# A change to a kernel

A Trainium2 kernel in raw Bass. Each change is traced through the code before it is run; then its result is given, and at the end why.

## The inputs

From the reference program:

~~~python
kernel_name = 'mk_seq_preln_d2_jaxref_r4_fa5cc8'
~~~

The reference program's inputs, by name, type and shape:

~~~text
L0_attn_hidden_states: float32 [16, 512, 256]
L0_attn_w_q: float32 [256, 256]
L0_attn_w_k: float32 [256, 256]
L0_attn_w_v: float32 [256, 256]
L0_attn_w_o: float32 [256, 256]
L0_ffn_fast_b: float32 [16, 16]
L0_ffn_w_fc: float32 [1024, 256]
L0_ffn_w_proj: float32 [256, 1024]
L0_ffn_u: float32 [1024, 16]
L0_ffn_v: float32 [16, 256]
L0_ffn_gate: float32 []
L1_attn_qkv_w: float32 [768, 256]
L1_attn_qkv_b: float32 [768]
L1_attn_out_w: float32 [256, 256]
L1_attn_out_b: float32 [256]
L1_ffn_W_in: float32 [2040, 256]
L1_ffn_b_in: float32 [2040]
L1_ffn_W_out: float32 [256, 2040]
~~~

## The kernel

This version passes the check below. Parts that the changes do not touch are left out, as marked.

~~~python
import concourse.bass as bass
from concourse import mybir
from contextlib import ExitStack
import numpy as np
F32 = mybir.dt.float32
F16 = mybir.dt.float16
ACT = mybir.ActivationFunctionType
ALU = mybir.AluOpType
AX = mybir.AxisListType
P = 128
B, S, D = 16, 512, 256
T = S // P
KD = D // P
H = 16
HD = D // H
HH = P // HD
G = 4
NG = H // G
QSCALE = HD ** -0.5
BLK = 256
F0 = 1024
M0 = F0 // P
PAR, DEPTH = 8, 7
NODES = 2 ** (DEPTH + 1) - 1
INNER = 2 ** DEPTH - 1
LEAVES = NODES - INNER
EPS = 1e-5
RANK = 16
HI, LO = 0, 1
QPART = [HI, HI, LO]
KPART = [HI, LO, HI]
SLOTS = len(QPART)
WS = 64.0
MROW = 96
NMR = 3 * (S // BLK)
KROWS = MROW + NMR
PAIR = 2
PAIRS = B // PAIR
PHASES = 8
ATT = {0: 0, 1: 1, 4: 2, 5: 3}
NATT = len(ATT)
UPD = 6
UNITS = PAIR * M0
TREES = PAIR * PAR
LEAD = {0: 5, 1: 6, 4: 5, 5: 6}
AHEAD = 15
NORM_AT = {11: 0, 12: 1, 13: 2, 15: 3}
LAST_MAX = H - 1 - LEAD[0]
T_AT, QK0_AT, V_AT, QK1_AT = LAST_MAX + 1, LAST_MAX + 2, LAST_MAX + 3, H - 1
def build(nc, t, out):
    ctx = ExitStack()
    with ctx:
        def sb(name, shape, dt=F32):
            return ctx.enter_context(nc.sbuf_tensor(name, shape, dt))
        def sem(name):
            return ctx.enter_context(nc.semaphore(name))
        x = [sb(f"x{q}", [P, T, D]) for q in range(PAIR)]
        h = sb("h", [P, T, D])
        hT = [sb(f"hT{i}", [P, 2, KD, S], F16) for i in range(PAIR)]
        wq = [sb(f"wq{l}", [P, 2, KD, D], F16) for l in range(2)]
        wk = [sb(f"wk{l}", [P, 2, KD, D], F16) for l in range(2)]
        wv = [sb(f"wv{l}", [P, 2, KD, D], F16) for l in range(2)]
        wo = [sb(f"wo{l}", [P, 2, KD, D], F16) for l in range(2)]
        wfc = sb("wfc", [P, 2, KD, F0], F16)
        wpt = sb("wpt", [P, M0, D], F16)
        sclb = sb("sclb", [P, D])
        win = sb("win", [P, 2, KD, PAR, NODES], F16)
        wout = sb("wout", [P, 2, PAR, 2, D], F16)
        bqk = sb("bqk", [P, 4])
        bv = sb("bv", [P, 1, D])
        bo = sb("bo", [P, D])
        bin_ = sb("bin_", [P, PAR, 2])
        binw = sb("binw", [P, PAR, 2])
        anc = sb("anc", [INNER, NODES], F16)
        thr = sb("thr", [P, 2])
        idf = sb("idf", [P, P])
        idb = sb("idb", [P, P], F16)
        gate = sb("gate", [P, 1])
        qst = sb("qst", [P, H, S], F16)
        kst = sb("kst", [P, H, S], F16)
        qk = sb("qk", [P, 2, S])
        parts = sb("parts", [P, 2, 4, S], F16)
        vn = sb("vn", [P, 2, T, H, 2 * HD])
        probs = sb("probs", [P, 2, T, G, S])
        oT = sb("oT", [P, NG, S])
        nmax = sb("nmax", [P, 2, T, 2, 2])
        nres = sb("nres", [P, 2, T, 2, 2])
        npart = sb("npart", [P, 2, T, 3, 2, 2], F16)
        nrow = sb("nrow", [2 * NMR, 2, S], F16)
        rden = sb("rden", [P, T, H])
        stats = sb("stats", [P, T, 6])
        mean = sb("mean", [P, T])
        dif = sb("dif", [P, T])
        vpe = sb("vpe", [P, T])
        rstd = sb("rstd", [P, T])
        mhalf = sb("mhalf", [P, T])
        zero = sb("zero", [P, T, 2, 2])
        pr = probs[:].rearrange("p a b c s -> p (a b c) s")
        rr = pr[:, 0:4, :]
        r2 = pr[:, 4:8, :]
        rhi = pr[:, 8:12, :].bitcast(F16).rearrange("p a (b s) -> p (a b) s", b=2)
        rlo = pr[:, 12:16, :].bitcast(F16).rearrange("p a (b s) -> p (a b) s", b=2)
        scaled = pr[:, 16:17, :].rearrange("p a s -> p (a s)")
        actv = pr[:, 0:4, :].rearrange("p (a b) s -> p a b s", a=2)
        masked = pr[:, 4:8, :].rearrange("p (a b) s -> p a b s", a=2)
        mhi = pr[:, 8:10, :].bitcast(F16).rearrange("p a (b s) -> p a b s", b=2)
        mlo = pr[:, 10:12, :].bitcast(F16).rearrange("p a (b s) -> p a b s", b=2)
        dec = pr[:, 12:13, :].bitcast(F16).rearrange("p o (a s) -> p (o a) s", a=2)
        def flat(lo, hi):
            return pr[:, lo:hi, :].rearrange("p a s -> p (a s)")
        wabs, tgt, tlt, scl, hlf, nhl = flat(0, 4), flat(4, 8), flat(8, 12), flat(12, 14), flat(14, 16), flat(16, 18)
        fbs, uTs, vs, g1 = flat(18, 19)[0:RANK, 0:RANK], flat(19, 21)[0:RANK], flat(21, 22)[0:RANK, 0:D], flat(22, 24)[0:RANK]
        raw_attn = flat(24, 32).rearrange("p (w k n) -> p w k n", w=8, k=KD)
        raw_fc = oT[:].rearrange("p a s -> p (a s)").rearrange("p (k n) -> p k n", k=KD)
        raw_in = qst[:].rearrange("p a s -> p (a s)").bitcast(F32)[:, 0:KD * PAR * NODES].rearrange("p (k n) -> p k n", k=KD)
        raw_out = kst[:].rearrange("p a s -> p (a s)").bitcast(F32).rearrange("p (a l e) -> p a l e", a=PAR, l=2)
        raw_pr = vn[:].rearrange("p a t h d -> p (a t h d)")[:, 0:M0 * D].rearrange("p (k n) -> p k n", k=M0)
        onesf, onesp = h[:, 0, 0:P], h[:, 1, 0:P]
        ps = ctx.enter_context(nc.psum_tensor("ps", [P, 8, S], F32))
        bank = [ps[:, i, :] for i in range(8)]
        w_in = sem("w_in")
        abs_done = sem("abs_done")
        mean_ps = sem("mean_ps")
        tern = sem("tern")
        g1_ps = sem("g1_ps")
        g1_sb = sem("g1_sb")
        low_ps = sem("low_ps")
        ones_set = sem("ones_set")
        pool_set = sem("pool_set")
        w_hi = sem("w_hi")
        w_lo = sem("w_lo")
        stack_zero = sem("stack_zero")
        krows_in = sem("krows_in")
        x_in = [sem(f"x_in{q}") for q in range(PAIR)]
        ln_stats = sem("ln_stats")
        ln_mv = sem("ln_mv")
        ln_rstd = sem("ln_rstd")
        ln_h = sem("ln_h")
        hT_ps = sem("hT_ps")
        hT_hi = sem("hT_hi")
        hT_lo = sem("hT_lo")
        xb_done = sem("xb_done")
        qk_ps = sem("qk_ps")
        v_ps = sem("v_ps")
        qk_sb = sem("qk_sb")
        qk_hi = sem("qk_hi")
        qk_lo = sem("qk_lo")
        v_sb = sem("v_sb")
        stack = [sem("stack0"), sem("stack1")]
        max_ps = sem("max_ps")
        max_rd = sem("max_rd")
        msplit = sem("msplit")
        mrow_ps = sem("mrow_ps")
        mrow_sb = sem("mrow_sb")
        mstack = [sem("mstack0"), sem("mstack1")]
        exp_ps = sem("exp_ps")
        exp_rd = sem("exp_rd")
        pv_step = sem("pv_step")
        oT_sb = sem("oT_sb")
        nat_ps = sem("nat_ps")
        rden_sb = sem("rden_sb")
        attn_sb = sem("attn_sb")
        aT_ps = sem("aT_ps")
        aT_hi = sem("aT_hi")
        aT_lo = sem("aT_lo")
        proj_ps = sem("proj_ps")
        acc_ps = sem("acc_ps")
        x_upd = sem("x_upd")
        fc_ps = sem("fc_ps")
        relu_rd = sem("relu_rd")
        sq = sem("sq")
        sq_hi = sem("sq_hi")
        sq_lo = sem("sq_lo")
        scl_mul = sem("scl_mul")
        vn_set = sem("vn_set")
        lg_ps = sem("lg_ps")
# ... lines 177 to 200 left out
        ALL_IN = 16 * (len(loads) - PAIR)
# ... lines 202 to 208 left out
        TERN = 17
        def head_at(ph, i):
            return bank[(2 if ph in (0, PHASES - 1) else 0) + i]
        def max_at(ph, e, tt):
            if ph % 2 == 0 and e < LEAD[ph]:
                return bank[tt % 2]
            return bank[(0, 1, 7)[(e % 2 * (T + 1) + tt) % 3]]
        def mrow_at(ph, p):
            if p == H // 2 - 1:
                return bank[7].bitcast(F16)
            return bank[2 + p if ph % 2 == 0 and p < 2 else 1].bitcast(F16)
        HID = [m if m < 2 else 2 + m % 2 for m in range(UNITS)]
        def tree_summed(eng, b, a, leaf):
            if a % PAR == PAR - 1 and leaf == 1:
                eng.wait_ge(acc_ps, b * (4 * T) + (3 + a // PAR) * T)
            else:
                eng.wait_ge(out_used, b * (PAIR * (2 * PAR - 1)) + (2 * a + leaf + 1 - a // PAR))
# ... lines 226 to 233 left out
            def load(b, q, wrap):
                sp.wait_ge(y_out[q], b * 16 + 16)
                sp.dma_start(x[q][:], t["x"][bass.ds(wrap * PAIR + q, 1)].rearrange("o (t p) d -> p (o t) d", p=P)).then_inc(x_in[q], 16)
            def stack_up(m):
                for hf in range(2):
                    for part in (HI, LO):
                        for c, (dst, slots) in enumerate(((qst, QPART), (kst, KPART))):
                            sp.wait_ge((qk_hi, qk_lo)[part], m * 4 + (2 * hf + c + 1))
                            for s in range(SLOTS):
                                if slots[s] == part:
                                    sp.dma_start(dst[s * HD:(s + 1) * HD, hf * HH:(hf + 1) * HH, :],
                                                 parts[:, part, 2 * hf + c, :]).then_inc(stack[hf], 16)
# ... lines 246 to 263 left out
        def _(pool):
# ... lines 265 to 268 left out
            def rstd_of(b, ph):
                pool.wait_ge(ln_mv, (b * PHASES + ph) * 7 + 7)
                nc.gpsimd.tensor_tensor(rstd[:], vpe[:], mhalf[:], ALU.pow).then_inc(ln_rstd, 1)
            def qk_low(n, c):
                pool.wait_ge(qk_sb, n * 4 + (c + 1))
                nc.gpsimd.tensor_tensor(parts[:, LO, c, :], qk[:, c % 2, :], parts[:, HI, c, :], ALU.subtract).then_inc(qk_lo, 1)
# ... lines 275 to 304 left out
            with pool.Fori(0, PAIRS) as b:
# ... lines 306 to 308 left out
                for m in range(UNITS):
                    pool.wait_ge(relu_rd, b * UNITS + (m + 1))
                    if m >= 4:
                        pool.wait_ge(sq_lo, b * UNITS + (m - 3))
                    nc.gpsimd.tensor_tensor(r2[:, m % 4, :], rr[:, m % 4, :], rr[:, m % 4, :], ALU.mult).then_inc(sq, 1)
                    if m == M0 + 3:
                        rstd_of(b, 4)
# ... lines 316 to 341 left out
        def _(act):
# ... lines 343 to 348 left out
            for i, (raw, hi, lo) in enumerate(w_parts):
                if i == len(w_parts) - 1:
                    act.wait_ge(tern, TERN)
                nc.scalar.activation(hi, raw, ACT.Copy, scale=WS).then_inc(w_hi, 1)
            def hT_high(b, ph):
                for k in range(KD):
                    act.wait_ge(hT_ps, (b * PHASES + ph) * KD + (k + 1))
                    nc.scalar.activation(hT[ph % 2][:, HI, k, :], head_at(ph, k), ACT.Copy).then_inc(hT_hi, 1)
            def qk_read(b, ph, c):
                n, l = b * NATT + ATT[ph], ph // 4
                act.wait_ge(qk_ps, n * 4 + (c + 1))
                scale = (1.0 if c % 2 else QSCALE) / WS
                bias = bqk[:, c:c + 1] if l else 0.0
                nc.scalar.activation(parts[:, HI, c, :], head_at(ph, c % 2), ACT.Identity, scale=scale, bias=bias).then_inc(qk_hi, 1)
                if c >= 2:
                    act.wait_ge(qk_lo, n * 4 + (c - 1))
                nc.scalar.activation(qk[:, c % 2, :], head_at(ph, c % 2), ACT.Identity, scale=scale, bias=bias).then_inc(qk_sb, 1)
            def values(b, ph):
                n = b * NATT + ATT[ph]
                for j in range(2):
                    act.wait_ge(v_ps, n * 2 + (j + 1))
                    nc.scalar.activation(vn[:, ph % 2, 2 * j:2 * j + 2, :, 0:HD].rearrange("p t a d -> p (t a) d"),
                                         head_at(ph, j).rearrange("p (a d) -> p a d", d=HD), ACT.Copy, scale=1.0 / WS).then_inc(v_sb, 2)
            def mrow_read(b, ph, p):
                n = b * NATT + ATT[ph]
                act.wait_ge(mrow_ps, n * (H // 2) + (p + 1))
                if p >= 2:
                    act.wait_ge(mstack[p % 2], n * (4 * 16) + 16 * (p // 2))
                nc.scalar.activation(nrow[:, p % 2, :], mrow_at(ph, p)[0:2 * NMR, 0:S], ACT.Copy).then_inc(mrow_sb, 1)
            def attention(b, ph):
                n = b * NATT + ATT[ph]
                for s in range(H + G + 1):
                    p = (s + LEAD[ph] - 1) // 2 - 1
                    if (s + LEAD[ph]) % 2 == 1 and p < H // 2:
                        mrow_read(b, ph, p)
                    if s == T_AT + 1:
                        hT_high(b, ph + 1)
                    if ph + 1 in ATT:
                        for c in {QK0_AT + 1: (0, 1), QK1_AT + 1: (2, 3)}.get(s, ()):
                            qk_read(b, ph + 1, c)
                        if s == V_AT + 1 and ph == 0:
                            values(b, ph + 1)
                        if s == AHEAD + 3:
                            mrow_read(b, ph + 1, 0)
                    if s % G == 0 and s >= 2 * G:
                        g = s // G - 2
                        act.wait_ge(pv_step, n * (4 * NG) + 4 * (g + 1))
                        nc.scalar.activation(oT[:, g, :], bank[6], ACT.Copy).then_inc(oT_sb, 1)
                    for hf in range(2):
                        if s < H:
                            g = s // G
                            if s % G == 0 and hf == 0 and g >= 2:
                                act.wait_ge(pv_step, n * (4 * NG) + 4 * (g - 1))
                            act.wait_ge(exp_ps, n * (2 * H) + (2 * s + hf + 1))
                            nc.scalar.activation(probs[:, g % 2, 2 * hf:2 * hf + 2, s % G, :],
                                                 ps[:, 2 + 2 * hf:4 + 2 * hf, :], ACT.Exp).then_inc(exp_rd, 1)
                if ph + 1 in ATT:
                    mrow_read(b, ph + 1, 1)
                for k in range(KD):
                    act.wait_ge(aT_ps, n * KD + (k + 1))
                    nc.scalar.activation(hT[ph % 2][:, HI, k, :], bank[2 + k], ACT.Copy).then_inc(aT_hi, 1)
            def send(b, q):
                act.wait_ge(y_sb, b * (PAIR * T) + (q + 1) * T)
                act.dma_start(out[bass.ds(b * PAIR + q, 1)].rearrange("o (t p) d -> p (o t) d", p=P), x[q][:]).then_inc(y_out[q], 16)
            hT_high(0, 0)
            qk_read(0, 0, 0)
            qk_read(0, 0, 1)
            values(0, 0)
            qk_read(0, 0, 2)
            qk_read(0, 0, 3)
            mrow_read(0, 0, 0)
            with act.Fori(0, PAIRS) as b:
                attention(b, 0)
                attention(b, 1)
                def square_high(m):
                    act.wait_ge(sq, b * UNITS + (m + 1))
                    nc.scalar.activation(rhi[:, m % M0, :], r2[:, m % 4, :], ACT.Copy).then_inc(sq_hi, 1)
                for m in range(UNITS):
                    act.wait_ge(fc_ps, b * UNITS + (m + 1))
                    if m >= 4:
                        act.wait_ge(sq, b * UNITS + (m - 3))
                    nc.scalar.activation(rr[:, m % 4, :], bank[HID[m]], ACT.Relu, scale=1.0 / WS).then_inc(relu_rd, 1)
                    if m >= 2:
                        square_high(m - 2)
                    if m == 3:
                        hT_high(b, 3)
                    if m == M0 + 4:
                        hT_high(b, 4)
                    if m == M0 + 5:
                        qk_read(b, 4, 0)
                        qk_read(b, 4, 1)
                square_high(UNITS - 2)
                square_high(UNITS - 1)
                qk_read(b, 4, 2)
                qk_read(b, 4, 3)
                mrow_read(b, 4, 0)
                attention(b, 4)
                attention(b, 5)
                for a in range(TREES):
                    for leaf, rows in ((1, LEAVES), (0, INNER)):
                        if leaf:
                            act.wait_ge(lg_ps, b * (2 * TREES) + (2 * a + 2))
                            if a >= 2:
                                act.wait_ge(masked_sb, b * (2 * TREES) + 2 * (a - 1))
                        else:
                            act.wait_ge(dec_sb, b * TREES + (a + 1))
                        nc.scalar.activation(actv[0:rows, a % 2, leaf, :], bank[leaf][0:rows], ACT.Silu, scale=1.0 / WS,
                                             bias=bin_[0:rows, a % PAR, leaf:leaf + 1]).then_inc(lg_act, 1)
                    if a == PAR - 1:
                        hT_high(b, 7)
                    if a == PAR + 2:
                        send(b, 0)
                    if a == TREES - 4:
                        hT_high(b + 1, 0)
                    if a == TREES - 3:
                        qk_read(b + 1, 0, 0)
                        qk_read(b + 1, 0, 1)
                    if a == TREES - 2:
                        values(b + 1, 0)
                    if a == TREES - 1:
                        qk_read(b + 1, 0, 2)
                        qk_read(b + 1, 0, 3)
                    for leaf, rows in ((0, INNER), (1, LEAVES)):
                        act.wait_ge(masked_sb, b * (2 * TREES) + (2 * a + leaf + 1))
                        if a >= 2:
                            tree_summed(act, b, a - 2, leaf)
                        nc.scalar.activation(mhi[0:rows, a % 2, leaf, :], masked[0:rows, a % 2, leaf, :], ACT.Copy).then_inc(mhi_sb, 1)
                send(b, 1)
                mrow_read(b + 1, 0, 0)
            for q in range(PAIR):
                act.wait_ge(y_out[q], 16 * PAIRS + 16)
        @block.vector
        def _(dve):
            dve.wait_ge(w_in, ALL_IN)
            nc.vector.memset(onesf, 1.0 / D).then_inc(ones_set, 1)
            nc.vector.memset(onesp, 1.0 / F0).then_inc(ones_set, 1)
            nc.vector.tensor_scalar_mul(bqk[:, 0:4:2], bqk[:, 0:4:2], QSCALE).then_inc(ones_set, 1)
            nc.vector.tensor_scalar_mul(binw[:], bin_[:], WS).then_inc(ones_set, 1)
            step = 0
            def bitlinear(w, K, N, src, seen):
                nonlocal step
                wf = w
                v3 = lambda a: a[:, 0:K * N].rearrange("p (k n) -> p k n", k=K)
                bc = lambda a: a[:, 0:N].rearrange("p (o n) -> p o n", o=1).to_broadcast([P, K, N])
                dve.wait_ge(mean_ps, seen)
                for ins in (
                    lambda: nc.vector.tensor_scalar_max(scl[:, 0:N], src, 1e-5),
                    lambda: nc.vector.tensor_scalar_mul(hlf[:, 0:N], scl[:, 0:N], 0.5),
                    lambda: nc.vector.tensor_scalar_mul(nhl[:, 0:N], scl[:, 0:N], -0.5),
# ... lines 498 to 501 left out
                    lambda: nc.vector.tensor_tensor(wf, wf, v3(tgt), ALU.add),
                    lambda: nc.vector.tensor_tensor(wf, wf, bc(scl), ALU.mult),
                ):
                    ins().then_inc(tern, 1)
# ... lines 506 to 508 left out
            K, N = M0, D
            v3 = lambda a: a[:, 0:K * N].rearrange("p (k n) -> p k n", k=K)
            bc = lambda a: a[:, 0:N].rearrange("p (o n) -> p o n", o=1).to_broadcast([P, K, N])
            dve.wait_ge(mean_ps, 3)
            nc.vector.tensor_scalar_max(sclb[:], bank[2][:, 0:D], 1e-5).then_inc(tern, 1)
            dve.wait_ge(tern, step + 1)
            nc.vector.tensor_scalar_mul(hlf[:, 0:N], sclb[:], 0.5).then_inc(tern, 1)
            nc.vector.tensor_scalar_mul(nhl[:, 0:N], sclb[:], -0.5).then_inc(tern, 1)
            dve.wait_ge(tern, step + 3)
            nc.vector.tensor_tensor(v3(tgt), raw_pr, bc(hlf), ALU.is_gt).then_inc(tern, 1)
            nc.vector.tensor_tensor(v3(tlt), raw_pr, bc(nhl), ALU.is_lt).then_inc(tern, 1)
            dve.wait_ge(tern, step + 5)
            nc.vector.tensor_tensor(wpt[:], v3(tgt), v3(tlt), ALU.subtract).then_inc(tern, 1)
            step += 6
            dve.wait_ge(tern, step)
            nc.vector.memset(vn[:], 1.0).then_inc(vn_set, 1)
            for k in range(KD):
                dve.wait_ge(low_ps, 2 * (k + 1))
                nc.vector.scalar_tensor_tensor(
                    raw_fc[:, k, :], ps[:, [0, 6][k]:[0, 6][k] + 2, :].rearrange("p a s -> p (a s)"), gate[:, 0:1],
                    raw_fc[:, k, :], ALU.mult, ALU.add).then_inc(tern, 1)
                step += 1
            assert step == TERN
            dve.wait_ge(tern, step)
            for i, (raw, hi, lo) in enumerate(w_parts):
                dve.wait_ge(w_hi, i + 1)
                nc.vector.scalar_tensor_tensor(lo, raw, WS, hi, ALU.mult, ALU.subtract).then_inc(w_lo, 1)
            dve.wait_ge(w_lo, len(w_parts))
            for st in (qst, kst):
                nc.vector.memset(st[32:64, :, :], 0.0).then_inc(stack_zero, 1)
                nc.vector.memset(st[64:MROW, :, :], 0.0).then_inc(stack_zero, 1)
            def stats_of(q, tt):
                nc.vector.bn_stats(stats[:, tt, :], x[q][:, tt, :]).then_inc(ln_stats, 1)
            def arrived(b, q):
                dve.wait_ge(x_in[q], b * 16 + 16)
                for tt in range(T):
                    stats_of(q, tt)
            def norm_step(b, ph, step):
                m = b * PHASES + ph
                even, odd = stats[:, :, 0:3], stats[:, :, 3:6]
                if step == 0:
                    dve.wait_ge(ln_stats, m * T + T)
                    nc.vector.tensor_tensor(mean[:], even[:, :, 1], odd[:, :, 1], ALU.add).then_inc(ln_mv, 1)
                    nc.vector.tensor_tensor(dif[:], even[:, :, 1], odd[:, :, 1], ALU.subtract).then_inc(ln_mv, 1)
                    nc.vector.tensor_tensor(vpe[:], even[:, :, 2], odd[:, :, 2], ALU.add).then_inc(ln_mv, 1)
                if step == 1:
                    dve.wait_ge(ln_mv, m * 7 + 3)
                    nc.vector.tensor_scalar(mean[:], mean[:], 0.5, None, ALU.mult).then_inc(ln_mv, 1)
                    nc.vector.tensor_tensor(dif[:], dif[:], dif[:], ALU.mult).then_inc(ln_mv, 1)
                    nc.vector.tensor_scalar(vpe[:], vpe[:], 1.0 / D, EPS, ALU.mult, ALU.add).then_inc(ln_mv, 1)
                if step == 2:
                    dve.wait_ge(ln_mv, m * 7 + 6)
                    nc.vector.scalar_tensor_tensor(vpe[:], dif[:], 0.25, vpe[:], ALU.mult, ALU.add).then_inc(ln_mv, 1)
                if step == 3:
                    dve.wait_ge(ln_rstd, m + 1)
                    for tt in range(T):
                        nc.vector.tensor_scalar(h[:, tt, :], x[ph % 2][:, tt, :], mean[:, tt:tt + 1], rstd[:, tt:tt + 1],
                                                ALU.subtract, ALU.mult).then_inc(ln_h, 1)
            def normalise(b, ph):
                for step in range(4):
                    norm_step(b, ph, step)
            def hT_low(b, ph):
                for k in range(KD):
                    dve.wait_ge(hT_hi, (b * PHASES + ph) * KD + (k + 1))
                    nc.vector.tensor_tensor(hT[ph % 2][:, LO, k, :], head_at(ph, k), hT[ph % 2][:, HI, k, :], ALU.subtract).then_inc(hT_lo, 1)
            def residual(b, ph, tt, ffn):
                if ffn:
                    dve.wait_ge(acc_ps, b * (4 * T) + ((ph - 2) * T + tt + 1))
                    given, scale = scaled[:, tt % 2 * D:(tt % 2 + 1) * D], 1.0
                    nc.vector.tensor_tensor(given, bank[4 + tt][:, 0:D], sclb[:], ALU.mult).then_inc(scl_mul, 1)
                    dve.wait_ge(scl_mul, b * (2 * T) + ((ph - 2) * T + tt + 1))
                else:
                    dve.wait_ge(proj_ps, (b * NATT + ATT[ph]) * 2 + (tt // 2 + 1))
                    given, scale = bank[4 + tt // 2][:, tt % 2 * D:(tt % 2 + 1) * D], 1.0 / WS
                nc.vector.scalar_tensor_tensor(x[ph % 2][:, tt, :], given, scale, x[ph % 2][:, tt, :], ALU.mult, ALU.add).then_inc(x_upd, 1)
                dve.wait_ge(x_upd, b * (UPD * T) + (ph * T + tt + 1))
                stats_of(ph % 2, tt)
            def values(b, ph):
                n = b * NATT + ATT[ph]
                for tt in range(T):
                    if tt % 2 == 0:
                        dve.wait_ge(v_ps, n * 2 + (tt // 2 + 1))
                    sv = head_at(ph, tt // 2)[:, tt % 2 * D:(tt % 2 + 1) * D].rearrange("p (a d) -> p a d", d=HD)
                    nc.vector.scalar_tensor_tensor(vn[:, ph % 2, tt, :, 0:HD], sv, 1.0 / WS, bv[:, 0, :].rearrange("p (a d) -> p a d", d=HD),
                                                   ALU.mult, ALU.add).then_inc(v_sb, 1)
            def maxima(b, ph, e):
                n, l, p = b * NATT + ATT[ph], ph // 4, e // 2
                if e % 2 == 0 and p >= 2:
                    dve.wait_ge(msplit, n * (4 * (H // 2)) + 4 * (p - 1))
                for tt in range(T):
                    dve.wait_ge(max_ps, n * (H * T) + (T * e + tt + 1))
                    if l == 0:
                        nc.vector.tensor_reduce(nmax[:, p % 2, tt, :, e % 2], max_at(ph, e, tt).rearrange("p (a s) -> p a s", s=BLK),
                                                AX.X, ALU.max, negate=True).then_inc(max_rd, 1)
                    else:
                        nc.vector.tensor_reduce(nmax[:, p % 2, tt, 0, e % 2:e % 2 + 1], max_at(ph, e, tt),
                                                AX.X, ALU.max, negate=True).then_inc(max_rd, 1)
            def attention(b, ph):
                n = b * NATT + ATT[ph]
                for e in range(LEAD[ph], H):
                    maxima(b, ph, e)
                    if e == min(NORM_AT) - 1 and ph == 0:
                        arrived(b, 1)
                    if e in NORM_AT:
                        norm_step(b, ph + 1, NORM_AT[e])
                hT_low(b, ph + 1)
                if ph + 1 in ATT:
                    if ph // 4 == 1:
                        values(b, ph + 1)
                    for e in range(LEAD[ph + 1] - 1):
                        maxima(b, ph + 1, e)
                for tt in range(T):
                    nat = bank[4 + tt % 2].rearrange("p (a c) -> p a c", c=2 * HD)
                    dve.wait_ge(nat_ps, n * T + (tt + 1))
                    nc.vector.reciprocal(rden[:, tt, :], nat[:, :, HD]).then_inc(rden_sb, 1)
                    dve.wait_ge(rden_sb, n * T + (tt + 1))
                    nc.vector.tensor_tensor(h[:, tt, :].rearrange("p (a d) -> p a d", d=HD), nat[:, :, 0:HD],
                                            rden[:, tt, :].rearrange("p (a o) -> p a o", o=1).to_broadcast([P, H, HD]),
                                            ALU.mult).then_inc(attn_sb, 1)
                for k in range(KD):
                    dve.wait_ge(aT_hi, n * KD + (k + 1))
                    nc.vector.tensor_tensor(hT[ph % 2][:, LO, k, :], bank[2 + k], hT[ph % 2][:, HI, k, :], ALU.subtract).then_inc(aT_lo, 1)
                if ph + 1 in ATT:
                    maxima(b, ph + 1, LEAD[ph + 1] - 1)
                if ph // 4 == 1:
                    dve.wait_ge(xb_done, b * PAIR + (ph % 2 + 1))
                for tt in range(T):
                    residual(b, ph, tt, False)
            def output(b, q):
                for tt in range(T):
                    dve.wait_ge(acc_ps, b * (4 * T) + ((2 + q) * T + tt + 1))
                    nc.vector.scalar_tensor_tensor(x[q][:, tt, :], bank[4 + tt][:, 0:D], 1.0 / WS, x[q][:, tt, :],
                                                   ALU.mult, ALU.add).then_inc(y_sb, 1)
            arrived(0, 0)
            normalise(0, 0)
            hT_low(0, 0)
            for e in range(LEAD[0]):
                maxima(0, 0, e)
            with dve.Fori(0, PAIRS) as b:
                attention(b, 0)
                attention(b, 1)
                def square_low(c):
                    dve.wait_ge(sq_hi, b * UNITS + (c + 1))
                    nc.vector.tensor_tensor(rlo[:, c % M0, :], r2[:, c % 4, :], rhi[:, c % M0, :], ALU.subtract).then_inc(sq_lo, 1)
                normalise(b, 3)
                for c in range(UNITS):
                    square_low(c)
                    if c == 0:
                        hT_low(b, 3)
                    if c == M0:
                        for tt in range(T):
                            residual(b, 2, tt, True)
                        normalise(b, 4)
                    if c == M0 + 2:
                        hT_low(b, 4)
                    if c == M0 + 4:
                        values(b, 4)
                maxima(b, 4, 0)
                maxima(b, 4, 1)
                for tt in range(T):
                    residual(b, 3, tt, True)
                    if tt < 3:
                        maxima(b, 4, tt + 2)
                attention(b, 4)
                attention(b, 5)
                for a in range(TREES):
                    dve.wait_ge(lg_ps, b * (2 * TREES) + (2 * a + 1))
                    if a >= 2:
                        dve.wait_ge(sel_ps, b * (2 * TREES) + 2 * (a - 1))
                    nc.vector.tensor_scalar(dec[0:INNER, a % 2, :], bank[0][0:INNER], binw[0:INNER, a % PAR, 0:1], 0.0,
                                            ALU.add, ALU.is_gt).then_inc(dec_sb, 1)
                    if a == PAR - 1:
                        hT_low(b, 7)
                    if a == TREES - 4:
                        hT_low(b + 1, 0)
                    for leaf, rows in ((0, INNER), (1, LEAVES)):
                        dve.wait_ge(sel_ps, b * (2 * TREES) + (2 * a + leaf + 1))
                        dve.wait_ge(lg_act, b * (2 * TREES) + (2 * a + 2))
                        if a >= 2:
                            dve.wait_ge(mlo_sb, b * (2 * TREES) + (2 * (a - 2) + leaf + 1))
                        nc.vector.scalar_tensor_tensor(
                            masked[0:rows, a % 2, leaf, :], bank[2 + leaf][0:rows], thr[0:rows, leaf:leaf + 1],
                            actv[0:rows, a % 2, leaf, :], ALU.is_equal, ALU.mult).then_inc(masked_sb, 1)
                    if a == 3:
                        normalise(b, 7)
                    if a == PAR + 1:
                        output(b, 0)
                    if a == TREES - 5:
                        arrived(b + 1, 0)
                        normalise(b + 1, 0)
                for e in range(2):
                    maxima(b + 1, 0, e)
                output(b, 1)
                for e in range(2, LEAD[0]):
                    maxima(b + 1, 0, e)
        @block.tensor
        def _(pe):
            mm = nc.tensor.matmul
            pe.wait_ge(w_in, ALL_IN)
            pe.wait_ge(ones_set, 4)
            pe.wait_ge(abs_done, 1)
            for j in range(2):
                for k in range(KD):
                    i = mm(bank[j], onesf, wabs[:, k * F0 + j * S:k * F0 + (j + 1) * S], start=k == 0, stop=k == KD - 1)
                i.then_inc(mean_ps, 1)
            pe.wait_ge(abs_done, 2)
            for k in range(M0):
                i = mm(bank[2][:, 0:D], onesp, wabs[:, k * D:(k + 1) * D], start=k == 0, stop=k == M0 - 1)
            i.then_inc(mean_ps, 1)
            for j in range(2):
                mm(bank[4 + j][0:RANK], fbs, uTs[:, j * S:(j + 1) * S], start=True, stop=True).then_inc(g1_ps, 1)
            pe.wait_ge(g1_sb, 1)
            pe.wait_ge(tern, 1)
            for k in range(KD):
                for j in range(2):
                    mm(bank[[0, 6][k] + j], vs[:, k * P:(k + 1) * P], g1[:, j * S:(j + 1) * S],
                       start=True, stop=True).then_inc(low_ps, 1)
            pe.wait_ge(w_lo, len(w_parts))
            pe.wait_ge(krows_in, 16)
            def product(out_ps, w, hf, width, src, before=None, moving=None):
                for k in range(KD):
                    for i, (a, c) in enumerate(((HI, HI), (LO, HI), (HI, LO))):
                        if before:
                            before(k, i)
                        if moving is None:
                            ins = mm(out_ps, w[:, a, k, hf:hf + width], src[:, c, k, :], start=k + i == 0, stop=k == KD - 1 and i == 2)
                        else:
                            ins = mm(out_ps, src[:, c, k, hf:hf + P], w[:, a, k, :], start=k + i == 0, stop=k == KD - 1 and i == 2)
                return ins
            def transposed(b, ph):
                m = b * PHASES + ph
                for tt in range(T):
                    pe.wait_ge(ln_h, m * T + (tt + 1))
                    for k in range(KD):
                        ins = nc.tensor.transpose(head_at(ph, k)[:, tt * P:(tt + 1) * P], h[:, tt, k * P:(k + 1) * P], idf[:])
                        if tt == T - 1:
                            ins.then_inc(hT_ps, 1)
            def hT_ready(b, ph):
                pe.wait_ge(hT_hi, (b * PHASES + ph) * KD + KD)
                pe.wait_ge(hT_lo, (b * PHASES + ph) * KD + KD)
            def qk_unit(b, ph, c, before=0):
                n, l = b * NATT + ATT[ph], ph // 4
                if c == 0:
                    hT_ready(b, ph)
                if c >= 2:
                    pe.wait_ge(v_sb, n * T + 2 * (c - 1))
                    if before:
                        pe.wait_ge(max_rd, n * (H * T) + before * T)
                product(head_at(ph, c % 2), (wq, wk)[c % 2][l], c // 2 * P, P, hT[ph % 2]).then_inc(qk_ps, 1)
            def v_units(b, ph):
                n, l = b * NATT + ATT[ph], ph // 4
                for tt in range(T):
                    if tt % 2 == 0:
                        pe.wait_ge(qk_sb, n * 4 + (tt // 2 + 1))
                    i = product(head_at(ph, tt // 2)[:, tt % 2 * D:(tt % 2 + 1) * D], wv[l], tt * P, P, hT[ph % 2], None, "tokens")
                    if tt % 2:
                        i.then_inc(v_ps, 1)
            def maxima(b, ph, e, tt):
                n = b * NATT + ATT[ph]
                v = T * e + tt
                if v == 0 and ph % 2:
                    pe.wait_ge(v_sb, n * T + T)
                    pe.wait_ge(mrow_sb, n * (H // 2))
                if v == 0 and ph == 4:
                    pe.wait_ge(v_sb, n * T + T)
                if v == {0: 0, 4: T}.get(ph, T * (QK1_AT - AHEAD + 1)):
                    pe.wait_ge(qk_sb, n * 4 + 4)
                if e % HH == 0 and tt == 0:
                    pe.wait_ge(stack[e // HH], n * (16 * 2 * SLOTS) + 16 * 2 * SLOTS)
                if ph % 2 == 0 and e < LEAD[ph]:
                    last = v - 1
                elif e % 2 == 0:
                    last = v - 2
                else:
                    last = v - 1 if tt < 2 else v - 2
                    if tt == 2 and e >= 3 and (ph % 2 or e > LEAD[ph]):
                        pe.wait_ge(mrow_sb, n * (H // 2) + (e - 1) // 2)
                if last > 0:
                    pe.wait_ge(max_rd, n * (H * T) + last)
                mm(max_at(ph, e, tt), qst[0:MROW, e, tt * P:(tt + 1) * P], kst[0:MROW, e, :],
                   start=True, stop=True).then_inc(max_ps, 1)
# ... lines 790 to 802 left out
            def scores(b, ph, s, hf):
                n = b * NATT + ATT[ph]
                v = 2 * s + hf
                if v == 0 and ph % 2 == 0:
                    pe.wait_ge(mrow_sb, n * (H // 2) + 2)
                if v >= 2:
                    pe.wait_ge(exp_rd, n * (2 * H) + (v - 1))
                elif hf == 1 and ph > 0:
                    pe.wait_ge(x_upd, b * (UPD * T) + ph * T)
                for kt in (2 * hf, 2 * hf + 1):
                    i = mm(bank[2 + kt], kst[0:KROWS, s, kt * P:(kt + 1) * P], qst[0:KROWS, s, :], start=True, stop=True)
                i.then_inc(exp_ps, 1)
            def hidden(b, m):
                ph = 2 + m // M0
                if m % M0 == 0:
                    hT_ready(b, ph)
                if m >= 4:
                    pe.wait_ge(relu_rd, b * UNITS + (m - 1))
                product(bank[HID[m]], wfc, m % M0 * P, P, hT[ph % 2]).then_inc(fc_ps, 1)
            def logits(b, a, leaf):
                ph = 6 + a // PAR
                rows = (INNER, LEAVES)[leaf]
                if a % PAR == 0 and leaf == 0:
                    hT_ready(b, ph)
                if a >= 1:
                    pe.wait_ge(lg_act, b * (2 * TREES) + 2 * a)
                product(bank[leaf][0:rows], win[:, :, :, a % PAR, :], leaf * INNER, rows, hT[ph % 2]).then_inc(lg_ps, 1)
            def attention(b, ph):
                n, l, nxt = b * NATT + ATT[ph], ph // 4, ph + 1
                if ph == 4:
                    pe.wait_ge(x_upd, b * (UPD * T) + ph * T)
                if ph % 2 == 0:
                    maxima_row(b, ph, 1)
# ... lines 836 to 877 left out
                def natural(tt):
                    if tt >= 2:
                        pe.wait_ge(attn_sb, n * T + (tt - 1))
                    for g in range(NG):
                        i = nc.tensor.transpose(bank[4 + tt % 2][:, g * P:(g + 1) * P], oT[:, g, tt * P:(tt + 1) * P], idf[:])
                    i.then_inc(nat_ps, 1)
                def aT_arrives(k, i):
                    if i == 0:
                        pe.wait_ge(aT_hi, n * KD + (k + 1))
                    if i == 2:
                        pe.wait_ge(aT_lo, n * KD + (k + 1))
                def projected(half):
                    for tt in (2 * half, 2 * half + 1):
                        i = product(bank[4 + half][:, tt % 2 * D:(tt % 2 + 1) * D], wo[l], tt * P, P, hT[ph % 2],
                                    None if tt else aT_arrives, "tokens")
                    i.then_inc(proj_ps, 1)
# ... lines 894 to 903 left out
                    pe.wait_ge(attn_sb, n * T + (tt + 1))
                    for k in range(KD):
                        i = nc.tensor.transpose(bank[2 + k][:, tt * P:(tt + 1) * P], h[:, tt, k * P:(k + 1) * P], idf[:])
                        if tt == T - 1:
                            i.then_inc(aT_ps, 1)
                if nxt == 2:
                    hidden(b, 1)
                if nxt == 6:
                    logits(b, 0, 1)
                if nxt in ATT:
                    maxima(b, nxt, LEAD[nxt] - 1, 0)
                    maxima(b, nxt, LEAD[nxt] - 1, 1)
                projected(0)
                if nxt in ATT:
                    maxima(b, nxt, LEAD[nxt] - 1, 2)
                    maxima(b, nxt, LEAD[nxt] - 1, 3)
                projected(1)
            def project(b, m, tt):
                c = m % M0
                for part in (rhi, rlo):
                    i = mm(bank[4 + tt][:, 0:D], part[:, c, tt * P:(tt + 1) * P], wpt[:, c, :],
                           start=c == 0 and part is rhi, stop=c == M0 - 1 and part is rlo)
                if c == M0 - 1:
                    i.then_inc(acc_ps, 1)
            def leave(a, leaf, tt):
                c, rows = a % PAR, (INNER, LEAVES)[leaf]
                for i, (part, w) in enumerate(((mhi, HI), (mhi, LO), (mlo, HI))):
                    ins = mm(bank[4 + tt][:, 0:D], part[0:rows, a % 2, leaf, tt * P:(tt + 1) * P], wout[0:rows, w, c, leaf, :],
                             start=c == 0 and leaf == 0 and i == 0, stop=c == PAR - 1 and leaf == 1 and i == 2)
                return ins
            def tree_sum(b, a):
                if a == 0:
                    pe.wait_ge(x_upd, b * (UPD * T) + UPD * T)
                if a == PAR:
                    pe.wait_ge(y_sb, b * (PAIR * T) + T)
                for leaf in range(2):
                    pe.wait_ge(mlo_sb, b * (2 * TREES) + (2 * a + leaf + 1))
                    for tt in range(T):
                        i = leave(a, leaf, tt)
                        if a % PAR == PAR - 1 and leaf == 1:
                            i.then_inc(acc_ps, 1)
                    if not (a % PAR == PAR - 1 and leaf == 1):
                        i.then_inc(out_used, 1)
            transposed(0, 0)
            qk_unit(0, 0, 0)
            qk_unit(0, 0, 1)
            v_units(0, 0)
            qk_unit(0, 0, 2)
            qk_unit(0, 0, 3)
            for e in range(LEAD[0]):
                for tt in range(T):
                    maxima(0, 0, e, tt)
            maxima_row(0, 0, 0)
            with pe.Fori(0, PAIRS) as b:
                attention(b, 0)
                attention(b, 1)
                for m in range(2, UNITS + 1):
                    if m < UNITS:
                        hidden(b, m)
                    if m >= M0 + 7:
                        maxima(b, 4, m - M0 - 7, 0)
                        maxima(b, 4, m - M0 - 7, 1)
                    if m >= 3:
                        c = m - 3
                        pe.wait_ge(sq_lo, b * UNITS + (c + 1))
                        if c % M0 == 0:
                            pe.wait_ge(x_upd, b * (UPD * T) + (2 + c // M0) * T)
                        for tt in range(T):
                            project(b, c, tt)
                        if m >= M0 + 7:
                            maxima(b, 4, m - M0 - 7, 2)
                            maxima(b, 4, m - M0 - 7, 3)
                    if m == 3:
                        pe.wait_ge(relu_rd, b * UNITS + 2)
                        transposed(b, 3)
                    if m == M0 + 4:
                        transposed(b, 4)
                    if m == M0 + 5:
                        qk_unit(b, 4, 0)
                        qk_unit(b, 4, 1)
                    if m == M0 + 6:
                        v_units(b, 4)
                    if m == M0 + 7:
                        qk_unit(b, 4, 2, 1)
                        qk_unit(b, 4, 3, 1)
                pe.wait_ge(sq_lo, b * UNITS + UNITS)
                for tt in range(T):
                    for m in (UNITS - 2, UNITS - 1):
                        project(b, m, tt)
                    if tt < 3:
                        for j in range(T):
                            maxima(b, 4, tt + 2, j)
                    if tt == 0:
                        maxima_row(b, 4, 0)
                attention(b, 4)
                attention(b, 5)
                for a in range(TREES + 1):
                    if 0 < a < TREES:
                        logits(b, a, 0)
                        logits(b, a, 1)
                    if a == PAR - 1 or TREES - 4 <= a < TREES:
                        pe.wait_ge(masked_sb, b * (2 * TREES) + 2 * a)
                    if a == PAR - 1:
                        transposed(b, 7)
                    if a == TREES - 4:
                        transposed(b + 1, 0)
                    if a == TREES - 3:
                        qk_unit(b + 1, 0, 0)
                        qk_unit(b + 1, 0, 1)
                    if a == TREES - 2:
                        v_units(b + 1, 0)
                    if a == TREES - 1:
                        qk_unit(b + 1, 0, 2)
                        qk_unit(b + 1, 0, 3)
                    if a >= 2:
                        tree_sum(b, a - 2)
                    if a == PAR - 1:
                        hT_ready(b, 7)
                    if a == TREES - 4:
                        hT_ready(b + 1, 0)
                    if a == TREES - 3:
                        pe.wait_ge(qk_sb, (b + 1) * (NATT * 4) + 2)
                    if a == TREES - 2:
                        pe.wait_ge(v_sb, (b + 1) * (NATT * T) + T)
                    if a == TREES - 1:
                        pe.wait_ge(qk_sb, (b + 1) * (NATT * 4) + 4)
                    if a < TREES:
                        pe.wait_ge(dec_sb, b * TREES + (a + 1))
                        for leaf, rows in ((0, INNER), (1, LEAVES)):
                            if a >= 1:
                                pe.wait_ge(masked_sb, b * (2 * TREES) + (2 * (a - 1) + leaf + 1))
                            mm(bank[2 + leaf][0:rows], anc[:, leaf * INNER:leaf * INNER + rows], dec[0:INNER, a % 2, :],
                               start=True, stop=True).then_inc(sel_ps, 1)
                pe.wait_ge(lg_act, b * (2 * TREES) + 2 * TREES)
# ... lines 1038 to 1047 left out
def bits(c):
    return c.astype(np.float16).view(np.uint16)
# ... lines 1050 to 1069 left out
def by_feature(w):
    return w.reshape(-1, H // HH, HH, HD).transpose(0, 1, 3, 2).reshape(-1, D)
def kernel(**inp):
# ... lines 1073 to 1097 left out
    for name, v in data.items():
        arrays[f"in_{name}"] = np.ascontiguousarray(v)
        t[name] = nc.dram_tensor(f"in_{name}", v.shape, mybir.dt.from_np(v.dtype), kind="ExternalInput").ap()
    out = nc.dram_tensor("out_0", (B, S, D), F32, kind="ExternalOutput").ap()
# ... lines 1102 to 1105 left out
~~~

## The check

Each version is built for the chip and then run in the instruction-level simulator with its race detector on. The run must end, and the outputs must be finite and agree with the reference within bounds. A version can fail by a data race, a semaphore race, a deadlock, NaN or inf, wrong values, a read of memory that it has not written, or a refusal by the build. The simulator fills memory that was never written with NaN and refuses most reads of bytes that still belong to an earlier tile.

## Change 1, to the kernel above

~~~diff
--- before.py
+++ after.py
@@ -100,7 +100,7 @@
         r2 = pr[:, 4:8, :]
         rhi = pr[:, 8:12, :].bitcast(F16).rearrange("p a (b s) -> p (a b) s", b=2)
         rlo = pr[:, 12:16, :].bitcast(F16).rearrange("p a (b s) -> p (a b) s", b=2)
-        scaled = pr[:, 16:17, :].rearrange("p a s -> p (a s)")
+        scaled = pr[:, 16:18, :].rearrange("p a (c d) -> p (a c) d", c=2)
         actv = pr[:, 0:4, :].rearrange("p (a b) s -> p a b s", a=2)
         masked = pr[:, 4:8, :].rearrange("p (a b) s -> p a b s", a=2)
         mhi = pr[:, 8:10, :].bitcast(F16).rearrange("p a (b s) -> p a b s", b=2)
@@ -424,12 +424,12 @@
                     act.wait_ge(sq, b * UNITS + (m + 1))
                     nc.scalar.activation(rhi[:, m % M0, :], r2[:, m % 4, :], ACT.Copy).then_inc(sq_hi, 1)
                 for m in range(UNITS):
+                    if m >= 2:
+                        square_high(m - 2)
                     act.wait_ge(fc_ps, b * UNITS + (m + 1))
                     if m >= 4:
                         act.wait_ge(sq, b * UNITS + (m - 3))
                     nc.scalar.activation(rr[:, m % 4, :], bank[HID[m]], ACT.Relu, scale=1.0 / WS).then_inc(relu_rd, 1)
-                    if m >= 2:
-                        square_high(m - 2)
                     if m == 3:
                         hT_high(b, 3)
                     if m == M0 + 4:
@@ -573,9 +573,7 @@
                     nc.vector.tensor_tensor(hT[ph % 2][:, LO, k, :], head_at(ph, k), hT[ph % 2][:, HI, k, :], ALU.subtract).then_inc(hT_lo, 1)
             def residual(b, ph, tt, ffn):
                 if ffn:
-                    dve.wait_ge(acc_ps, b * (4 * T) + ((ph - 2) * T + tt + 1))
-                    given, scale = scaled[:, tt % 2 * D:(tt % 2 + 1) * D], 1.0
-                    nc.vector.tensor_tensor(given, bank[4 + tt][:, 0:D], sclb[:], ALU.mult).then_inc(scl_mul, 1)
+                    given, scale = scaled[:, tt, :], 1.0
                     dve.wait_ge(scl_mul, b * (2 * T) + ((ph - 2) * T + tt + 1))
                 else:
                     dve.wait_ge(proj_ps, (b * NATT + ATT[ph]) * 2 + (tt // 2 + 1))
@@ -651,11 +649,16 @@
                     dve.wait_ge(sq_hi, b * UNITS + (c + 1))
                     nc.vector.tensor_tensor(rlo[:, c % M0, :], r2[:, c % 4, :], rhi[:, c % M0, :], ALU.subtract).then_inc(sq_lo, 1)
                 normalise(b, 3)
+                def scale_out(ph):
+                    for tt in range(T):
+                        dve.wait_ge(acc_ps, b * (4 * T) + ((ph - 2) * T + tt + 1))
+                        nc.vector.tensor_tensor(scaled[:, tt, :], bank[4 + tt][:, 0:D], sclb[:], ALU.mult).then_inc(scl_mul, 1)
                 for c in range(UNITS):
                     square_low(c)
                     if c == 0:
                         hT_low(b, 3)
                     if c == M0:
+                        scale_out(2)
                         for tt in range(T):
                             residual(b, 2, tt, True)
                         normalise(b, 4)
@@ -665,6 +668,7 @@
                         values(b, 4)
                 maxima(b, 4, 0)
                 maxima(b, 4, 1)
+                scale_out(3)
                 for tt in range(T):
                     residual(b, 3, tt, True)
                     if tt < 3:
@@ -966,9 +970,11 @@
                     if m >= 3:
                         c = m - 3
                         pe.wait_ge(sq_lo, b * UNITS + (c + 1))
-                        if c % M0 == 0:
-                            pe.wait_ge(x_upd, b * (UPD * T) + (2 + c // M0) * T)
+                        if c == 0:
+                            pe.wait_ge(x_upd, b * (UPD * T) + 2 * T)
                         for tt in range(T):
+                            if c == M0:
+                                pe.wait_ge(scl_mul, b * (2 * T) + (tt + 1))
                             project(b, c, tt)
                         if m >= M0 + 7:
                             maxima(b, 4, m - M0 - 7, 2)
~~~

### Trace

1. The diff, hunk by hunk.
 - `scaled` becomes rows 16:18 of `pr`, viewed as [P, 4, 256]; it was row 16 alone.
 - ACT FFN loop: `square_high(m - 2)` moves ahead of the `fc_ps` wait and the ReLU. It touches `rhi`, `r2`, `sq`, `sq_hi`.
 - DVE `residual`, ffn branch: the `acc_ps` wait and the multiply into `scaled` go; the `scl_mul` wait stays, with slot `tt`.
 - DVE `scale_out(ph)` is new: four `acc_ps` waits, four multiplies of banks 4..7, four `scl_mul` increments. It is called at `c == M0` for phase 2.
 - `scale_out(3)` is called before the phase 3 residual loop.
 - PE: at c=0 the `x_upd` wait stays; at c=8 it becomes `scl_mul >= 8b + tt + 1` before each `project`.

2. The view. `pr` has 2*4*4 = 32 rows of 512 fp32. Rows 16 and 17 hold 1024 values, and splitting each into 2x256 gives 4 slots of D=256. Slot tt matches `bank[4 + tt][:, 0:D]` and `sclb`. `rlo` ends at row 15, so the FFN buffers do not overlap. A DVE `tensor_tensor` with one PSUM input and SBUF output is legal.

3. Does row 17 collide with attention, which uses it as `probs[:, 1, 0, 1, :]`? The phase 2 multiply follows `acc_ps`, raised by PE projections issued after the attention work on PE, where the Trainium skill (TensorE page) states matmuls complete in program order. On the other side, `attention(b, 4)` on PE begins with `pe.wait_ge(x_upd, b * 24 + 16)`, before its scores allow an exp into rows 16 or 17. Those 16 updates include all phase 3 residuals, which read `scaled`. In setup `nhl` used these rows, on DVE, long before. Closed.

4. Do the slots survive from phase 2 to phase 3? Each `residual(b, 2, tt, True)` waits on its own `x_upd` after reading slot tt, so all four reads are complete before `scale_out(3)`. The read of slot tt follows `scl_mul >= 8b + 4(ph-2) + tt + 1`. Eight increments per b match `2 * T`. Closed.

5. The ACT move. At m=2, `square_high(0)` waits `sq >= 1`; Pool's square 0 needs `relu_rd >= 1`, given at m=0. At m=10, `square_high(8)` waits `sq >= 9`; Pool needs `relu_rd >= 9` and `sq_lo >= 5`, neither behind this point on ACT. At m=15, `square_high(13)` needs `relu_rd >= 14` and `sq_lo >= 10`. DVE reaches square 9 once `normalise(b, 4)` clears; that needs Pool's `rstd_of` at m=11, hence ReLU 11, which ACT issues after `square_high(9)`. Square 9 needs `relu_rd >= 10` only. No cycle.

6. Does the move expose `rhi` to an overwrite? `square_high(8)` writes `rhi[:, 0]`, read by `project(b, 0, tt)`. It is now preceded only by ReLU 9's `fc_ps >= 10`. `hidden(9)` is issued on PE at m=9, after `project` c=5 at m=8, so project 0 is complete. In general `square_high(8+k)` is behind at least project 4+k and needs k. `r2` slots remain held by Pool's `sq_lo` wait, and `rr` by the `sq` wait before ReLU. Closed.

7. The c=8 hunk. PE at m=11 needs `sq_lo >= 9`; DVE issues `square_low(8)` first, then `scale_out(2)`. Its waits are `acc_ps >= 1..4` (b=0), all raised by project c=7 at PE m=10, with no DVE result needed between the four tt. DVE then gives `scl_mul` 1..4. PE overwrites bank 4+tt only after multiply tt has completed. The residual no longer reads the banks, so dropping `x_upd >= 12` loses nothing there. Closed.

8. `scale_out(3)`, with b=0. DVE issues `maxima(b, 4, 0)`, `maxima(b, 4, 1)`, then waits `acc_ps >= 5`, 6, 7, 8 in turn, before any further maxima. Who raises 5..8? PE, after `sq_lo >= 16`:
 `for tt in range(T): for m in (14, 15): project(b, m, tt)`, then `if tt < 3: for j in range(T): maxima(b, 4, tt + 2, j)`.
 At tt=0 PE raises `acc_ps` to 5. It then issues maxima of head 2 before it can reach project tt=1. Unlike phase 2, the four increments are not contiguous.

9. Are those maxima free of DVE? For ph=4, e=2 < `LEAD[4]` = 5, so `last = v - 1`, v = 8 + j. n = 2 for b=0, base n*64 = 128.
 - j=0: waits `max_rd >= 128 + 7`; heads 0 and 1 gave 8. Passes.
 - j=1: waits `128 + 8`. Passes.
 - j=2: waits `128 + 9`. The ninth increment comes from DVE's `maxima(b, 4, 2)`, first tile.
 DVE issues that after `residual(b, 3, 0, True)`, which stands after all of `scale_out(3)`.

10. Both sides together. DVE performs multiply 0 on `acc_ps` 5, then blocks on `acc_ps >= 6`. PE blocks at `max_rd >= 137` and never reaches `project(b, 14, 1)`, `project(b, 15, 1)`, which would raise `acc_ps` to 6. Can another instruction raise either? `max_rd` is incremented only in DVE `maxima`. `acc_ps` is incremented only in PE `project` and `tree_sum`, both later on the blocked queue. In the older order DVE ran residual 0, then maxima 2, then residual 1, which met PE's alternation. `maxima_row(b, 4, 0)` at tt=0 is left out in part, but it comes after the blocked matmul in PE's order, so it cannot help.

11. The cycle holds on every schedule in the first trip, b=0. The remaining places (view, slots, ACT order, c=8 wait) showed no earlier race or bad read. The forecast is a hang at DVE `acc_ps >= 6` against PE `max_rd >= 137`.

Verdict before the run: it deadlocks (chance of passing: 2 in 100).

### Result

The version deadlocked.

~~~text
DeadlockException: Deadlock detected!
simulate(): machine quiescent with 13 timeline(s) still parked — deadlock:
  Core 0: DVE waits for PE, PE waits for DVE.
  The program has branches, so an instruction said to be still to come may never run.
  Core 0: DVE is stuck at I-4068 (TensorTensor, kernel.py:655): acc_ps (Sem149) is 5 and must be >= 6. PE I-6934 (Matmult, kernel.py:928) adds 1 on each pass of its loop, and PE is stuck in that loop at I-7191; 15 more instructions would add to it.
  Core 0: PE is stuck at I-7191 (Matmult, kernel.py:792): max_rd (Sem132) is 136 and must be >= 137. DVE I-3170 (TensorReduce, kernel.py:599) adds 1 on each pass of its loop, and DVE i
~~~

## Trying a fix

Steps 8 to 10 found this fault: DVE I-4068 holds acc_ps at 5, needing 6, while PE I-7191 holds max_rd at 136, needing 137. A repair must restore multiply, residual, maxima per tt in phase 3; `scale_out(2)` meets uninterrupted projections and can stay whole.

~~~diff
--- before.py
+++ after.py
@@ -650,6 +650,6 @@
                     nc.vector.tensor_tensor(rlo[:, c % M0, :], r2[:, c % 4, :], rhi[:, c % M0, :], ALU.subtract).then_inc(sq_lo, 1)
                 normalise(b, 3)
-                def scale_out(ph):
-                    for tt in range(T):
+                def scale_out(ph, tiles=range(T)):
+                    for tt in tiles:
                         dve.wait_ge(acc_ps, b * (4 * T) + ((ph - 2) * T + tt + 1))
                         nc.vector.tensor_tensor(scaled[:, tt, :], bank[4 + tt][:, 0:D], sclb[:], ALU.mult).then_inc(scl_mul, 1)
@@ -669,6 +669,6 @@
                 maxima(b, 4, 0)
                 maxima(b, 4, 1)
-                scale_out(3)
-                for tt in range(T):
+                for tt in range(T):
+                    scale_out(3, (tt,))
                     residual(b, 3, tt, True)
                     if tt < 3:
~~~

DVE now waits for `acc_ps` 5, finishes residual 0 and starts `maxima(b, 4, 2)`, which raises `max_rd` to 137 before it asks for `acc_ps` 6. The counts stay at eight `scl_mul` per trip, and slot reuse still follows the phase 2 `x_upd` waits. What remains is a fault that the hang hid, in the earlier ACT squares, in row 17 or in the PE wait at c=8; their orderings appear closed, with left-out lines the main uncertainty. Chance of passing: 93 in 100.

The patched version passed the check.

The run confirms that the cycle is gone, in the simulator and not on a chip. The patch cures it, giving up the hoisted batch in phase 3 but keeping it in phase 2. "A repair must restore" is too strong: PE could issue all its phase 3 projections before the head 2 maxima. "DVE I-4068 holds `acc_ps`" should read waits on it, and likewise PE I-7191 waits on `max_rd`. No run tested the ACT move or c=8 wait alone.

## Why change 1 failed

The deciding rule is from the code: each in-order queue waits for an increment queued behind the other's wait. Before the change the multiply stood inside `residual`, so DVE alternated with the maxima as PE does. The Trainium skill's page on debugging hangs lists unsatisfiable semaphore waits as a cause, so a chip would hang too (not run).

The trace in hindsight. The forecast was right, by the right cause; steps 8 to 10 decided it.

Step 5 has one false phrase: "Square 9 needs `relu_rd >= 10` only". Pool at m=9 also waits for `sq_lo >= 6`. DVE supplies that before it reaches `scale_out(2)`, so no cycle follows.

Step 3 rests partly on left-out attention lines for the last reads and first writes of the `probs` rows. The patched version keeps the same view, ACT order and `scl_mul` wait at c=8, and it passed with them together. That shows no fault from them in the simulator; it does not prove each alone, or on a chip.

To carry over. When a batch of waits is hoisted out of a per-tile loop, check that the producer can raise all those counts without first needing, directly or through another engine, work that the consumer issues only after the batch. Check each call site: here the same helper was safe at phase 2 and deadlocked at phase 3.
